# A change to a kernel

A Trainium2 kernel in raw Bass. Each change is traced through the code before it is run; then its result is given, and at the end why.

## The inputs

From the reference program:

~~~python
kernel_name = 'mk_gnn_ffn_d2_gnn_r16_b8f389'
~~~

The reference program's inputs, by name, type and shape:

~~~text
x: float32 [3125, 256]
src: int32 [100000]
dst: int32 [100000]
edge_weight: float32 [100000]
L0_gnn_weight: float32 [5, 256, 256]
L0_gnn_w_ih: float32 [768, 256]
L0_gnn_w_hh: float32 [768, 256]
L0_gnn_b_ih: float32 [768]
L0_gnn_b_hh: float32 [768]
L0_ffn_W1: float32 [256, 1024]
L0_ffn_b1: float32 [1024]
L0_ffn_Wg: float32 [1024, 8]
L0_ffn_bg: float32 [8]
L0_ffn_Wd: float32 [8, 1024, 256]
L0_ffn_bd: float32 [8, 256]
L1_gnn_W: float32 [8, 256, 32]
L1_gnn_a: float32 [8, 160]
L1_ffn_gate_w: float32 [256, 16]
L1_ffn_gate_b: float32 [16]
L1_ffn_w1: float32 [16, 256, 512]
L1_ffn_b1: float32 [16, 512]
L1_ffn_w2: float32 [16, 512, 256]
L1_ffn_b2: float32 [16, 256]
L1_ffn_gamma: float32 [256]
L1_ffn_beta: float32 [256]
~~~

## The kernel

This version passes the check below. Parts that the changes do not touch are left out, as marked.

~~~python
import numpy as np
import concourse.bass as bass
from concourse import mybir
from contextlib import ExitStack
F32 = mybir.dt.float32
I32 = mybir.dt.int32
BF = mybir.dt.bfloat16
ALU = mybir.AluOpType
ACT = mybir.ActivationFunctionType
AX = mybir.AxisListType.X
AXY = mybir.AxisListType.XY
N = 3125
NB = 25
# ... lines 14 to 25 left out
NG = 7
# ... lines 27 to 38 left out
        self.mem = mem
# ... lines 40 to 84 left out
HEAD = "const bf edges0 edges1 table zeros zeroed0 zeroed1 tails"
NZEROED = NG * 8
def head_sync(q, a, cn, eds, zt, s, ADS, r, ro):
    for h, m in enumerate(eds):
# ... lines 89 to 96 left out
    for h, m in enumerate(eds):
# ... lines 98 to 108 left out
    for h, AD in enumerate(ADS):
# ... lines 110 to 113 left out
def head_vector(v, cn, s, hbuf):
    v.memset(hbuf[0][:, 24, :], 0.0).then_inc(s["tails"].sem, 1)
# ... lines 116 to 124 left out
    for level in range(1, levels + 1):
# ... lines 126 to 135 left out
def halves(x, n, kind, block):
    h, full = block // 2, n // block * block
    out, alone = [], []
    if full:
        v = x[:, 0:full].rearrange("p (m b) -> p m b", b=block)
        lo, hi = v[:, :, 0:h], v[:, :, h:block]
        out.append((lo, hi[:, :, ::-1] if kind == "flip" else hi))
    over = n - full - h
    if over > 0 and kind == "flip":
        mid = full + h
        out.append((x[:, mid - over:mid], x[:, mid:mid + over][:, ::-1]))
        if over < h:
            alone.append(x[:, full:mid - over])
    elif over > 0:
        out.append((x[:, full:full + over], x[:, full + h:n]))
        if over < h:
            alone.append(x[:, full + over:full + h])
    elif n > full:
        alone.append(x[:, full:n])
# ... lines 155 to 157 left out
def like(buf, pairs):
    out, at = [], 0
    for a, b in pairs:
# ... lines 161 to 164 left out
        out.append(v if len(a.shape) == 2 else v.rearrange("p (m h) -> p m h", m=a.shape[1]))
# ... lines 166 to 174 left out
def turned(m, where, x, PS, bank):
    for k in range((m.J + 3) // 4):
        j0, j1 = 4 * k, min(4 * k + 4, m.J)
        n = j1 - j0
        if where == "toN":
            yield (j0, j1, x[:, 0:m.A * m.J].rearrange("p (a g) -> p g a", g=m.J)[:, j0:j1, :],
                   PS[:, bank + k, 0:n * 128].rearrange("p (g a) -> p g a", g=n)[:, :, 0:m.A])
        else:
            yield (j0, j1, x[0:m.A, j0 * 128:j1 * 128].rearrange("p (g e) -> p g e", g=n),
                   PS[0:m.A, bank + k, 0:n * 128].rearrange("p (g e) -> p g e", g=n))
# ... lines 185 to 189 left out
def turn_keys(v, m, PS, where, level, out):
    for j0, j1, dst, src in turned(m, where, out, PS, 0):
        ins = v.tensor_tensor(dst, src, sign_of(m, where, level, j0, j1), ALU.mult)
    return ins
def into(t, PS, part, ident):
    src, (bank, rows, cols) = part
# ... lines 196 to 199 left out
def edges_counts(m):
    return {"turned": m.turns + 1, "keys": m.sorts, "diff": m.sorts, "mask": m.sorts, "copied": m.sorts, "kt": m.turns,
# ... lines 202 to 217 left out
def weights_plan(m):
    out, n, turns, buf = [], 0, 0, 0
    for where, kind, block in network(m.levels):
        out.append((where, kind, block, n, turns, buf))
# ... lines 222 to 226 left out
def edges_gpsimd(g, m, s):
    for i, (where, kind, block, n, turns, buf) in enumerate(weights_plan(m)):
# ... lines 229 to 233 left out
        g.wait_ge(*s["turned"](turns + 1))
# ... lines 235 to 261 left out
def edges_tensor(t, m, s, PS, ident, r, ro):
    for i, (where, kind, block, n, turns, buf) in enumerate(weights_plan(m)):
# ... lines 264 to 266 left out
        t.wait_ge(*s["turned"](turns + 1))
        for part in turn_parts(m, where, m.K[i % NK], 0):
            ins = into(t, PS, part, ident)
# ... lines 270 to 273 left out
        for part in turn_parts(m, where, m.W["T" if where == "toN" else "N"][buf], 2):
            ins = into(t, PS, part, ident)
# ... lines 276 to 287 left out
def edges_scalar(c, m, loaded, s, PS, r, ro):
    c.wait_ge(*loaded)
    for where, kind, block, n, turns, buf in weights_plan(m):
        if where in ("toN", "toT"):
            c.wait_ge(*s["wt"](turns + 1))
            for j0, j1, dst, src in turned(m, where, m.W[where[2]][0], PS, 2):
# ... lines 294 to 306 left out
def edges_order(v, m, s, PS, plan, i):
    where, kind, block, n, turns, buf = plan[i]
    if i >= NK - 1 and not m.second:
        before = plan[i - NK + 2]
        v.wait_ge(*s["diff"](before[3]))
    if where in ("toN", "toT"):
        v.wait_ge(*s["kt"](turns + 1))
        turn_keys(v, m, PS, where, kind, m.K[(i + 1) % NK]).then_inc(s["turned"].sem, 1)
# ... lines 315 to 318 left out
    v.wait_ge(*s["turned"](turns + 1))
# ... lines 320 to 323 left out
        ins = v.tensor_tensor(hi, a, b, ALU.max)
    for x, y in zip(alone, still):
        ins = v.tensor_copy(y, x)
# ... lines 327 to 344 left out
        ins = v.copy_predicated(o, bc(masks[0].unsqueeze(2), list(o.shape)), w[:, :, ::-1, :])
# ... lines 346 to 350 left out
def edges_vector(v, m, hd, loaded, s, st, PS):
# ... lines 352 to 366 left out
    v.tensor_tensor(m.K[0][0:A, 0:Wd].rearrange("p (g e) -> p g e", g=m.J),
                    m.fs[0:A].rearrange("p (g e) -> p g e", g=m.J), signs, ALU.mult).then_inc(s["turned"].sem, 1)
# ... lines 369 to 397 left out
def cells_tensor(t, m, ed, s, es, PS, ident):
# ... lines 399 to 414 left out
    for part in turn_parts(ed, "toN", m.SX, 0):
        into(t, PS, part, ident)
    for part in turn_parts(ed, "toN", m.fa, 2):
        ins = into(t, PS, part, ident)
    ins.then_inc(s["back"].sem, 1)
def cells_scalar(c, m, ed, s, PS, SF):
    c.wait_ge(*s["back"](1))
    for j0, j1, dst, src in turned(ed, "toN", SF, PS, 0):
        c.activation(dst, src, ACT.Copy).then_inc(s["sf"].sem, 1)
def cells_vector(v, m, ed, cn, s, es, hd, st, PS, aidx):
# ... lines 425 to 475 left out
    for j0, j1, dst, src in turned(ed, "toN", aidx, PS, 2):
# ... lines 477 to 532 left out
LISTS = "step loaded counts counts_ps turned keys kt listed ends seg segs"
def lists_memory(ar):
# ... lines 535 to 558 left out
    beside = at + 2048 + 2560
    assert beside + 2560 <= ar.top
    m.early = [ar.mem[:, at + 512 * k:at + 512 * k + 512] for k in range(4)]
    m.early += [ar.mem[:, beside + 512 * k:beside + 512 * k + 512] for k in range(5)]
# ... lines 563 to 569 left out
def lists_store(q, m, s, SEGD):
    q.wait_ge(*s["ends"](1))
    for k, row in enumerate((0, T2 * 128 + 1)):
# ... lines 573 to 584 left out
def level_at(l, q):
    step = listed_at(l, q)
    if step is not None and 1 <= step - LEVELS_AT <= LAST_LEVEL + 1:
# ... lines 588 to 607 left out
def lists_turn(t, m, s, PS, ident, turn):
    level, back = turn // 2 + 1, turn % 2
# ... lines 610 to 613 left out
    t.wait_ge(*s["turned"](1 + 2 * turn))
    parts = list(turn_parts(m, "toT" if back else "toN", m.K[i % 2], 0))
    for h in range(2):
        for src, (_, rows, cols) in parts[4 * h:4 * h + 4]:
# ... lines 618 to 623 left out
def lists_first(v, m, cn, s, st, PS):
    A, K = m.A, m.K
# ... lines 626 to 668 left out
    v.tensor_tensor(K[0][0:A].rearrange("p (g e) -> p g e", g=m.J), K[1][0:A].rearrange("p (g e) -> p g e", g=m.J),
                    bc(m.sgt[0:A, 0, :].unsqueeze(2), [A, m.J, 128]), ALU.mult).then_inc(s["turned"].sem, 1)
def lists_compare(v, m, s, i, n, halves_turned, where, kind, block):
    P, C = sized(m, where)
    v.wait_ge(*s["turned"](halves_turned + 1))
# ... lines 674 to 679 left out
        ins = v.tensor_tensor(hi, a, b, ALU.max)
    for x, y in zip(alone, still):
        ins = v.tensor_copy(y, x)
# ... lines 683 to 689 left out
def lists_level(v, m, cn, s, PS, level):
    i, n, turn = steps_until(level)
    for where, steps in (("toN", level), ("toT", 7)):
        for h in range(2):
            v.wait_ge(*s["kt"](2 * turn + h + 1))
            turn_half(v, m, cn, PS, where, level, m.K[(i + 1) % 2], HALF_BANKS[h], h).then_inc(s["turned"].sem, 1)
# ... lines 696 to 709 left out
    st.mark(v.tensor_copy(L.blkw.rearrange("p (u k j) -> p j k u", k=4, j=4),
                          m.blkf.rearrange("p (j k u) -> p j k u", j=4, k=4)))
def lists_last(v, m, L, s, st, PS):
    v.wait_ge(*s["keys"](NSORT))
    st.mark(v.tensor_copy(m.ti, m.K[(NSORT + NTURN) % 2][0:104]))
    v.wait_ge(st.sem, st.n)
    st.mark(v.tensor_single_scalar(m.tj, m.ti, 4095, ALU.bitwise_and))
    st.mark(v.tensor_single_scalar(m.ti, m.ti, 12, ALU.logical_shift_right))
    v.wait_ge(st.sem, st.n)
    st.mark(v.tensor_copy(m.tf, m.tj))
    st.mark(v.tensor_copy(m.seg, m.ti))
    v.wait_ge(st.sem, st.n)
    st.mark(v.tensor_single_scalar(m.tj, m.ti, 127, ALU.bitwise_and))
    st.mark(v.tensor_scalar(m.tf, m.tf, float(N), None, ALU.is_ge))
    v.wait_ge(st.sem, st.n)
    v.scalar_tensor_tensor(m.seg, m.tf, 5000.0, m.seg, ALU.mult, ALU.add).then_inc(s["seg"].sem, 1)
    st.mark(v.tensor_copy(m.tg, m.tj))
    v.wait_ge(st.sem, st.n)
    st.mark(v.scalar_tensor_tensor(L.slT[0:104], m.tf, 128.0, m.tg, ALU.mult, ALU.add))
    v.wait_ge(st.sem, st.n)
    v.wait_ge(*s["seg"](1))
    for h in range(2):
        _, _, dst, src = half_turned(m, "toN", m.ki, PS, HALF_BANKS[h], h)
        v.wait_ge(*s["kt"](2 * NTURN + h + 1))
        v.tensor_copy(dst, src).then_inc(s["turned"].sem, 1)
    v.wait_ge(*s["turned"](2 * NTURN + 3))
    v.wait_ge(st.sem, st.n)
    st.mark(v.tensor_single_scalar(m.ib, m.ki, 4095, ALU.bitwise_and))
    v.wait_ge(st.sem, st.n)
    st.mark(v.tensor_copy(m.df, m.ib))
    st.mark(v.tensor_scalar(m.ki, m.ki, 12, 127, ALU.logical_shift_right, ALU.bitwise_and))
    v.wait_ge(st.sem, st.n)
    st.mark(v.tensor_copy(m.sl, m.ki))
    st.mark(v.tensor_scalar(L.nsl, m.df, float(N), -128.0, ALU.is_ge, ALU.mult))
    st.mark(v.tensor_scalar(m.df, m.df, float(N - 1), None, ALU.min))
    v.wait_ge(st.sem, st.n)
    st.mark(v.tensor_tensor(L.nsl, L.nsl, m.sl, ALU.subtract))
    v.tensor_copy(L.idxD, m.df).then_inc(s["listed"].sem, 1)
    v.wait_ge(*s["listed"](1))
    v.wait_ge(st.sem, st.n)
LN_SEMS = "ln_step ln_var ln_sd ln_nb y_v y_a"
def ln_memory(ar):
    m = Box()
    m.st, m.mv, m.sd, m.nb = ar.mk(NB, 6), ar.mk(NB, 2), ar.mk(NB), ar.mk(NB)
    return m
def ln_by_scalar(b):
    return b % 5 in (1, 3)
def ln_ready(s, b):
    n = sum(ln_by_scalar(k) == ln_by_scalar(b) for k in range(b + 1))
    return s["y_a" if ln_by_scalar(b) else "y_v"](n)
def ln_vector(v, m, s, dst, src):
    for b in range(NB):
        v.bn_stats(m.st[:, b, :], src[:, b, :]).then_inc(s["ln_step"].sem, 1)
    for b in range(NB):
        v.wait_ge(*s["ln_step"](b + 1))
        v.bn_aggr(m.mv[:, b, :], m.st[:, b, :]).then_inc(s["ln_var"].sem, 1)
    v.wait_ge(*s["ln_sd"](1))
    v.reciprocal(m.sd, m.sd).then_inc(s["ln_step"].sem, 1)
    v.wait_ge(*s["ln_step"](NB + 1))
    v.scalar_tensor_tensor(m.nb, m.mv[:, :, 0], -1.0, m.sd, ALU.mult, ALU.mult).then_inc(s["ln_nb"].sem, 1)
    for b in range(NB):
        if not ln_by_scalar(b):
            v.tensor_scalar(dst[:, b, :], src[:, b, :], m.mv[:, b, 0:1], m.sd[:, b:b + 1],
                            ALU.subtract, ALU.mult).then_inc(s["y_v"].sem, 1)
def ln_scalar(c, m, s, dst, src, epsc):
    c.wait_ge(*s["ln_var"](NB))
    c.activation(m.sd, m.mv[:, :, 1], ACT.Sqrt, bias=epsc).then_inc(s["ln_sd"].sem, 1)
    c.wait_ge(*s["ln_nb"](1))
    for b in range(NB):
        if ln_by_scalar(b):
            c.activation(dst[:, b, :], src[:, b, :], ACT.Identity, bias=m.nb[:, b:b + 1],
                         scale=m.sd[:, b:b + 1]).then_inc(s["y_a"].sem, 1)
NPAN = 3
LAST = NG - 1
class Item:
    def __init__(self, l, q, outs, k, f=None):
        self.l, self.q, self.outs, self.k, self.f = l, q, outs, k, f
def in_items(lo, hi):
    n = (hi - lo + 4) // 5
    size = (hi - lo + n - 1) // n
# ... lines 790 to 797 stand in the diff
def planned():
    ring, gathers, parts, beside, behind = [], {}, [], {}, {}
    def put(item):
        ring.append(item)
        return len(ring) - 1
    def part(q, items, banks):
        parts.append(Part(q, items, banks, all(x.q != q for x in parts)))
        return len(parts) - 1
    f = 0
    for q in range(NG):
        at = []
        for k, outs in enumerate(first_items(q)):
            at.append(put(Item(0, q, outs, k, f)))
            f += 1
# ... lines 812 to 823 stand in the diff
    return ring, gathers, parts, beside, behind
# ... lines 825 to 830 stand in the diff
    return GATHERS[l, q][-1] + 1
def evicted(n, banks):
    return max([0] + [k + 1 for k in range(n) if set(PARTS_EARLY[k].banks) & set(banks)])
ROUNDS = (LN_SEMS + " x w wt wi_ps wi wi_out wi_in panel0 panel1 panel2 more0 more1 summed stored0 stored1 stored2 panel_used agg_a agg_v ht_ps ht rz_ps nn_ps rz_read "
          "nn_read rz_sig n_in n_tanh h_new brz g_step tail gathered part")
def load_rows(q, dst, src, sem):
    q.dma_start(dst[:, 0:24, :], src[0:3072, :].rearrange("(b p) d -> p b d", p=128)).then_inc(sem, 16)
    q.dma_start(dst[0:TAIL, 24, :], src[3072:N, :]).then_inc(sem, 16)
def rounds_sync(q, a, m, s, hd, ADS, lm, li, SEGD, du, ce, WID):
    q.wait_ge(*s["wi"](PRODUCTS))
    for l in range(1, 5):
        q.dma_start(WID[l - 1], m.products[l].rearrange("p f n -> p (f n)")).then_inc(s["wi_out"].sem, 16)
    q.wait_ge(*s["wi_out"](64))
    q.wait_ge(*hd["tails"](1))
    load_rows(q, m.hbuf[0], a["x"], s["x"].sem)
    q.dma_start(m.whh[:, :, :], a["w_hhT"].rearrange("(k p) n -> p k n", p=128)).then_inc(s["w"].sem, 16)
    q.dma_start(m.brz, spread(a["b_ih"][0:512])).then_inc(s["w"].sem, 16)
    q.dma_start(m.bt, spread(a["b_hh"][0:512])).then_inc(s["w"].sem, 16)
    q.dma_start(m.bin_, spread(a["b_ih"][512:768])).then_inc(s["w"].sem, 16)
    q.dma_start(m.bhn, spread(a["b_hh"][512:768])).then_inc(s["w"].sem, 16)
    of_first, of_second = (AD[0:ASIZE, :].rearrange("(q p n) o -> q p (n o)", q=NG, p=128) for AD in ADS)
    def sides(matrix, dst, i):
        x = LOADS[i]
        w, n = cols_of(x.q), len(x.outs)
        b = block_at(x.outs[-1])
        src = matrix[x.q, :, b * 512:(b + n) * 512]
        if w == slice(0, 512):
            return src, dst.rearrange("p a b -> p (a b)")[:, 0:n * 512]
        return src.rearrange("p (a b) -> p a b", a=n)[:, :, w], sub_panel(dst, x)
    def panel(i):
        src, dst = sides(of_first, m.pan[i % NPAN], i)
        q.dma_start(dst, src).then_inc(s[f"panel{i % NPAN}"].sem, 16)
    def more(i):
        x = LOADS[i]
        if x.k == 0:
            for n in range(2):
                q.wait_ge(ce[f"scattered{n}"].sem, due[n][x.q])
        src, dst = sides(of_second, m.more[x.f % 2], i)
        q.dma_start(dst, src).then_inc(s[f"more{x.f % 2}"].sem, 16)
    def keep(i):
        dst, src = sides(of_first, m.pan[i % NPAN], i)
        q.dma_start(dst, src).then_inc(s[f"stored{i % NPAN}"].sem, 16)
    def products(l):
        q.dma_start(m.WI[l % 2].rearrange("p f n -> p (f n)"), WID[l - 1]).then_inc(s["wi_in"].sem, 16)
    q.wait_ge(*ce["due"](2))
    due = [[q.value_load(du.due[n][0:1, r:r + 1], min_val=16 * CGRP, max_val=LANDED[1][n]) for r in range(NG)] for n in range(2)]
    for n in range(2):
        q.wait_ge(*ce[f"first{n}"](LANDED[0][n]))
    for i in range(NPAN):
        panel(i)
    q.wait_ge(*s["ht"](NB))
    q.wait_ge(*s["brz"](1))
    for i in range(2):
        more(i)
    for i, x in enumerate(LOADS):
        ahead = LOADS[i + 2] if i + 2 < NPANELS else x
# ... lines 887 to 893 stand in the diff
        if x.l in (1, 2, 3) and x.k == 0 and x.q == 3:
            q.wait_ge(*s["nn_ps"](NB * x.l))
            products(x.l + 1)
        if i == GATHERS[2, 0][0]:
            q.wait_ge(*s["agg_v"](2 * NG))
            q.wait_ge(*s["agg_a"](2 * NG))
            lists_sync(q, a, lm, li)
        if i + NPAN < NPANELS:
            q.wait_ge(*s["panel_used"](i + 1))
# ... lines 903 to 910 stand in the diff
    if n <= 5:
        return buffer[:, 0:n, w]
    return buffer.rearrange("p a b -> p (a b)")[:, 0:n * 128].rearrange("p (a b) -> p a b", a=n)
def rounds_tensor_first(t, m, s, PS, ident):
    for b in range(NB):
        t.wait_ge(*ln_ready(s, b))
        if b >= 2:
            t.wait_ge(*s["ht"](b - 1))
        for f in range(2):
            ins = t.transpose(PS[:, 6 + b % 2, f * 128:(f + 1) * 128], m.hbuf[0][:, b, f * 128:(f + 1) * 128], ident)
        ins.then_inc(s["ht_ps"].sem, 1)
def rounds_tensor(t, m, cn, s, PS, lm, li):
    ident = cn.ident
    t.wait_ge(*s["ht"](NB))
# ... lines 925 to 941 stand in the diff
            if q < NG:
                rounds_gather(t, m, s, PS, l, q, ident, lm, li, level)
                if q and listed_at(l, q - 1) == KEYS:
                    lists_count(t, lm, cn, li, PS)
            if q >= 1:
# ... lines 947 to 960 stand in the diff
def rounds_products(t, m, PS, h, banks, i, o, start, stop):
    x = LOADS[i]
    w, b = cols_of(x.q), block_at(o)
    pan = sub_panel(m.pan[i % NPAN], x)
    for f in range(2):
        ins = t.matmul(PS[:, banks[f], w], lhsT=h[:, b, f * 128:(f + 1) * 128], rhs=pan[:, x.outs[-1] - o, :],
                       start=start, stop=stop)
    return ins
def rounds_part(t, m, s, PS, n, q):
    part = PARTS_EARLY[n]
    if part.banks == (0, 1):
        t.wait_ge(*s["agg_a"](q + 1))
        t.wait_ge(*s["agg_v"](q + 1))
    else:
        t.wait_ge(*s["rz_read"](24 if q == LAST else 4 * q + 4))
    t.wait_ge(*s["part"](evicted(n, part.banks)))
    first, last = part.items[0][1][0], part.items[-1][1][-1]
    for i, outs in part.items:
        if LOADS[i].f is None:
            t.wait_ge(*s[f"panel{i % NPAN}"](16 * (i // NPAN + 1)))
        for o in outs:
# ... lines 982 to 991 stand in the diff
            t.wait_ge(*s["agg_a"](q))
            t.wait_ge(*s["agg_v"](q))
            t.wait_ge(*s["part"](evicted(issued, (0, 1))))
        for o in LOADS[i].outs:
            ins = rounds_products(t, m, PS, m.hbuf[0], (0, 1), i, o, o == first, o == last)
        if q == LAST:
            if i == at[-1]:
                ins.then_inc(s["gathered"].sem, 1)
        elif i not in early:
            ins.then_inc(s["panel_used"].sem, 1)
# ... lines 1002 to 1012 stand in the diff
    for k, i in enumerate(at):
        t.wait_ge(*s[f"panel{i % NPAN}"](16 * (i // NPAN + 1)))
        if k == 0:
            t.wait_ge(*s["agg_a"](l * NG + q))
            t.wait_ge(*s["agg_v"](l * NG + q))
        for o in LOADS[i].outs:
            t.wait_ge(*s["h_new"](NB * (l - 1) + o + 1))
            ins = rounds_products(t, m, PS, m.hbuf[l % 2], (0, 1), i, o, o == first, o == last)
        ins.then_inc(s["panel_used"].sem, 1)
        if k == 0 and level:
            t.wait_ge(*s["rz_read"](NB * l + 4 * (q - 1)))
            lists_turn(t, lm, li, PS, ident, 2 * level - 2)
        if k == 2 and level and level <= LAST_LEVEL:
            lists_turn(t, lm, li, PS, ident, 2 * level - 1)
        if l > 1 and q == 0 and k < 2:
            rounds_turn(t, m, s, PS, l - 1, NB - 2 + k, ident)
    if l == 1 and q == 0:
        rounds_turn(t, m, s, PS, 0, NB - 1, ident)
def rounds_gates(t, m, s, PS, l, o):
    i, b = NB * l + o, block_at(o)
    (at, n), r = place_of(o), i % 2
    ag = m.aggT[o // 4 % 2]
    t.wait_ge(*s["ht"](i + 1))
    if l:
        t.wait_ge(*s["wi_in"](16 * l))
    else:
        t.wait_ge(*s["wi"](PRODUCTS))
    if i >= 2:
        t.wait_ge(*s["rz_read"](i - 1))
        t.wait_ge(*s["nn_read"](i - 1))
    rz = PS[0:n, 2 + r, :]
    for f in range(2):
        t.matmul(rz, lhsT=ag[:, f, at:at + n], rhs=m.WI[l % 2][:, f, 0:512], start=(f == 0), stop=False)
    for f in range(2):
        ins = t.matmul(rz, lhsT=m.hT[:, b, f, 0:n], rhs=m.whh[:, f, 0:512], start=False, stop=(f == 1))
    ins.then_inc(s["rz_ps"].sem, 1)
    for f in range(2):
        t.matmul(PS[0:n, 4 + r, 0:256], lhsT=ag[:, f, at:at + n], rhs=m.WI[l % 2][:, f, 512:768],
                 start=(f == 0), stop=(f == 1))
    for f in range(2):
        ins = t.matmul(PS[0:n, 4 + r, 256:512], lhsT=m.hT[:, b, f, 0:n], rhs=m.whh[:, f, 512:768],
                       start=(f == 0), stop=(f == 1))
    ins.then_inc(s["nn_ps"].sem, 1)
def rounds_turn(t, m, s, PS, l, o, ident):
    i, b = NB * l + o, block_at(o)
    n = rows_of(b)
    t.wait_ge(*s["h_new"](i + 1))
    t.wait_ge(*s["ht"](NB + i))
    for f in range(2):
        ins = t.transpose(PS[:, 6, f * 128:f * 128 + n], m.hbuf[(l + 1) % 2][0:n, b, f * 128:(f + 1) * 128],
                          ident[0:n, 0:n])
    ins.then_inc(s["ht_ps"].sem, 1)
def rounds_scalar(c, m, s, PS, epsc):
    ln_scalar(c, m.ln, s, m.hbuf[0], m.hbuf[0], epsc)
    for b in range(NB):
        c.wait_ge(*s["ht_ps"](b + 1))
        c.activation(m.hT[:, b, :, :], two(PS[:, 6 + b % 2, 0:256]), ACT.Copy).then_inc(s["ht"].sem, 1)
    def turned(l, o):
        i, b = NB * l + o, block_at(o)
        n = rows_of(b)
        c.wait_ge(*s["ht_ps"](NB + i + 1))
        c.activation(m.hT[:, b, :, 0:n], two(PS[:, 6, 0:256])[:, :, 0:n], ACT.Copy).then_inc(s["ht"].sem, 1)
    def evict(l, q):
        w = cols_of(q)
        if l or q < LAST:
            c.wait_ge(*s["panel_used"](used(l, q)))
        else:
            c.wait_ge(*s["gathered"](1))
        if l * NG + q >= 2:
            c.wait_ge(*s["nn_ps"](gates_until(l, q - 2)))
        c.activation(m.aggT[q % 2][:, 0, w], PS[:, 0, w], ACT.Copy).then_inc(s["agg_a"].sem, 1)
    def gates(l, q):
        for o in outs_of(q):
            i = NB * l + o
            n, r = rows_of(block_at(o)), i % 2
            zr, t3 = m.rz[r][0:n], m.nn[r][0:n]
            c.wait_ge(*s["rz_read"](i + 1))
# ... lines 1090 to 1098 stand in the diff
    for l in range(1, 5):
        for q in range(NG + 1):
            if q < NG and l > 1:
                evict(l, q)
            if q >= 1:
                gates(l, q - 1)
        if l < 4:
            turned(l, NB - 1)
def gates_until(l, q):
    if q < 0:
        l, q = l - 1, q + NG
    return NB * l + min(4 * q + 4, NB)
def rounds_vector_first(v, m, s):
    v.memset(m.hbuf[1][:, 24, :], 0.0).then_inc(s["tail"].sem, 1)
    v.wait_ge(*s["w"](80))
    v.tensor_tensor(m.brz, m.brz, m.bt, ALU.add).then_inc(s["brz"].sem, 1)
    v.wait_ge(*s["x"](32))
    ln_vector(v, m.ln, s, m.hbuf[0], m.hbuf[0])
    v.wait_ge(*s["brz"](1))
def rounds_vector(v, m, s, PS, cn, lm, L, li, lst):
    st = Steps(s["g_step"].sem)
    v.wait_ge(*s["tail"](1))
    def evict(l, q):
        w = cols_of(q)
        if l or q < LAST:
            v.wait_ge(*s["panel_used"](used(l, q)))
        else:
            v.wait_ge(*s["gathered"](1))
        if l * NG + q >= 2:
            v.wait_ge(*s["nn_ps"](gates_until(l, q - 2)))
        if l != 1:
            v.tensor_copy(m.aggT[q % 2][:, 1, w], PS[:, 1, w]).then_inc(s["agg_v"].sem, 1)
            return
        if q == 0:
            v.wait_ge(*s["part"](len(PARTS_EARLY)))
        for f, name in enumerate(("agg_a", "agg_v")):
            v.tensor_tensor(m.aggT[q % 2][:, f, w], PS[:, f, w], m.early[q][f][:, w], ALU.add).then_inc(s[name].sem, 1)
    def part(n):
        x = PARTS_EARLY[n]
        w = cols_of(x.q)
        v.wait_ge(*s["panel_used"](x.items[-1][0] + 1))
        if not x.fresh:
            v.wait_ge(*s["part"](n))
        for f in range(2):
            early = m.early[x.q][f][:, w]
            if x.fresh:
                ins = v.tensor_copy(early, PS[:, x.banks[f], w])
            else:
                ins = v.tensor_tensor(early, early, PS[:, x.banks[f], w], ALU.add)
        ins.then_inc(s["part"].sem, 1)
    for f in range(5):
        rounds_sum(v, m, s, f)
    for q in range(NG):
        firsts = [LOADS[i].f for i in GATHERS[0, q + 1]] if q < LAST else []
        evict(0, q)
        if 0 < q < LAST:
            part(BESIDE[q])
        for k, o in enumerate(outs_of(q)):
            rounds_update(v, m, s, PS, st, 0, o)
            if firsts and not BEHIND_OF[q] and k in (1, 2):
                rounds_sum(v, m, s, firsts.pop(0))
        for n in BEHIND_OF[q]:
            if n == BEHIND_OF[q][-1]:
                for _ in range(2):
                    rounds_sum(v, m, s, firsts.pop(0))
            part(n)
        for f in firsts:
            rounds_sum(v, m, s, f)
    part(BESIDE[LAST])
    for l in range(1, 5):
        for q in range(NG + 1):
            if q < NG:
                evict(l, q)
            if q >= 1:
                for o in outs_of(q - 1):
                    rounds_update(v, m, s, PS, st, l, o)
            step, level = listed_at(l, q), level_at(l, q)
            if step == KEYS:
                lists_first(v, lm, cn, li, lst, PS)
            elif step == BLOCKS:
                lists_blocks(v, lm, L, cn, lst)
                lists_within(v, lm, li, range(1, 5))
            elif step == WITHIN:
                lists_within(v, lm, li, range(5, 8))
            elif level and level <= LAST_LEVEL:
                lists_level(v, lm, cn, li, PS, level)
            elif level:
                lists_last(v, lm, L, li, lst, PS)
def rounds_sum(v, m, s, f):
    i = FIRSTS[f]
    pan, more = sub_panel(m.pan[i % NPAN], LOADS[i]), sub_panel(m.more[f % 2], LOADS[i])
    v.wait_ge(*s[f"panel{i % NPAN}"](16 * (i // NPAN + 1)))
    v.wait_ge(*s[f"more{f % 2}"](16 * (f // 2 + 1)))
    v.tensor_tensor(pan, pan, more, ALU.add).then_inc(s["summed"].sem, 1)
def rounds_update(v, m, s, PS, st, l, o):
# ... lines 1194 to 1196 left out
    h0, h1 = m.hbuf[l % 2][0:n, b, :], m.hbuf[(l + 1) % 2][0:n, b, :]
# ... lines 1198 to 1214 left out
def residual_sync(q, a, X, ro, s, h, hs):
    q.wait_ge(*ro["panel_used"](NPANELS))
# ... lines 1217 to 1254 left out
        ins = t.matmul(PS[:, 2 + lo // 512, 0:hi - lo], lhsT=cn.ones, rhs=oh[:, lo:hi], start=True, stop=True)
# ... lines 1256 to 1323 left out
        ins = t.matmul(PS[:, bank, 0:2 * m.NT], lhsT=m.R[0:n, b, :], rhs=m.T2[0:n, b, :, :].rearrange("p k t -> p (k t)"),
                       start=(chunk == 0 and b == 0), stop=(chunk == chunks - 1 and b == NB - 1))
# ... lines 1326 to 1384 left out
def hidden_tensor(t, m, s, PS, ident):
    for q in range(NG):
        n = len(blocks_of(q)) * 128
        HT = m.HTs[q % 2]
        for j, b in enumerate(blocks_of(q)):
# ... lines 1390 to 1414 left out
        for j, b in enumerate(blocks_of(q)):
# ... lines 1416 to 1428 left out
def hidden_scalar(c, m, s, PS, epsc):
    ln_scalar(c, m.ln, s, m.Y, m.X, epsc)
    for q in range(NG):
        n = len(blocks_of(q)) * 128
        for j, b in enumerate(blocks_of(q)):
# ... lines 1434 to 1598 left out
def nodes_memory(ar, early):
# ... lines 1600 to 1616 left out
    top, ar.top = ar.top, early
# ... lines 1618 to 1721 left out
def nodes_coefficients(v, m, s, st):
# ... lines 1723 to 1729 left out
    for i, coef in enumerate((cS, cD)):
# ... lines 1731 to 1836 left out
def logits_tensor(t, m, nd, L, cn, s, PS, pregs):
    parts = nd.H3.rearrange("p b n -> p (b n)")
    def weigh(p):
# ... lines 1840 to 1844 left out
        ins = t.matmul(PS[:, 7, 0:256], lhsT=nd.A[:, 120 - a:248 - a], rhs=m.x[p % NXD], start=(p % 16 == 0), stop=False)
        if p % 16 == 15:
            t.wait_ge(*s["zd"](p + 1))
            t.wait_ge(*s["zs"](2 * u + 2))
            for z in (m.Zs[u % 2], m.Zd[u % 2]):
                for i in range(2):
                    ins = t.matmul(PS[:, 7, i * 128:i * 128 + 128], lhsT=z[:, i * 128:i * 128 + 128], rhs=cn.ident,
                                   start=False, stop=(z is m.Zd[u % 2] and i == 1))
        ins.then_inc(s["lin_ps"].sem, 1)
    for n in range(NP2 + 5):
        if n < NP2:
# ... lines 1856 to 1869 left out
            for f in range(2):
                for part in range(3):
                    t.matmul(PS[:, bank, f * 256:f * 256 + 256], lhsT=parts[:, bass.ds(at * 99 + (part * NROW + 8 + f * 128), 128)],
                             rhs=slots, start=False, stop=(f == 1 and part == 2))
# ... lines 1874 to 1876 left out
            own = parts[:, bass.ds(at * 99, 3 * NROW)].rearrange("p (t n) -> p t n", t=3)[:, :, 0:8]
# ... lines 1878 to 2005 left out
PARTS = [*range(12, 12 - NSUB, -1), *range(13 - NSUB)]
# ... lines 2007 to 2015 left out
def maxima_tensor(t, m, fr, nd, s, last, PS, ident):
# ... lines 2017 to 2019 left out
    for k, x in enumerate((last, fr.head, fr.whole, nd.PEN[:, 0:1])):
        ins = t.transpose(PS[0:1, 0, k * 128:(k + 1) * 128], x, ident)
# ... lines 2022 to 2024 left out
        ins = t.transpose(PS[:, 1, k:k + 1], m.back[0:1, k, :], ident[0:1, 0:1])
    ins.then_inc(s["carry_ps"].sem, 1)
    for k, part in enumerate(PARTS):
# ... lines 2028 to 2030 left out
        for j in range(4):
            g = 4 * part + j
            ins = t.transpose(PS[:, 2 + k % 4, j * 128:(j + 1) * 128], nd.MX[:, g * 128:(g + 1) * 128], ident)
        ins.then_inc(s["back_ps"].sem, 1)
def maxima_scalar(c, m, nd, s, PS):
    for k in range(14):
# ... lines 2037 to 2043 left out
        if k:
            part = PARTS[k - 1]
            c.wait_ge(*s["back_ps"](k))
            c.activation(nd.lin[:, 4 * part:4 * part + 4, :, :].rearrange("p g a h -> p (g a h)"),
                         PS[:, 2 + (k - 1) % 4, :], ACT.Copy).then_inc(s["lin"].sem, 1)
def subtracted(e, nd, part):
    x = slice(512 * part, 512 * part + 512)
# ... lines 2051 to 2055 left out
def maxima_vector(v, m, nd, s, st, PS):
    LAST, HEAD, WHOLE, LINK = range(4)
# ... lines 2058 to 2071 left out
    st.mark(v.tensor_tensor_scan(t3[:, 1:129], t1[:, 0:128], e[:, LAST, :], -BIG, ALU.add, ALU.max))
# ... lines 2073 to 2110 left out
def weight_parts(n):
    lo, hi, out = 8 * n, min(8 * n + 8, 2 * NPAIR), []
    while lo < hi:
        end = min(hi, lo // 52 * 52 + 52)
        out.append((lo, end))
# ... lines 2116 to 2132 left out
def lin_ready(s, i):
    return s["lin"](max(PARTS.index(part) for part in range((2 * i % 52 + 1) // 4 + 1)) + 1 if i < NWAVE else 13)
# ... lines 2135 to 2204 left out
                         scale=-1.0).then_inc(s["on"].sem, 1)
# ... lines 2206 to 2441 left out
        ins = t.matmul(PS[:, 2 + lo // 512, 0:min(512, n - lo)], lhsT=cn.ones, rhs=m.G[:, lo:min(lo + 512, n)], start=False,
                       stop=True)
# ... lines 2444 to 2486 left out
                         ALU.add).then_inc(s["before"].sem, 1)
# ... lines 2488 to 2720 left out
def finish_vector(v, m, f, s, PS):
    lo, groups = 0, 0
    for b in range(NB):
        n = rows_of(b)
        for k, gate in enumerate((m.wa, m.ew)):
# ... lines 2726 to 2757 left out
class Signals:
# ... lines 2759 to 2766 left out
    def twice(self, counts, first, before):
        if first is None:
            return {name: Signal(self.fresh(name), 0) for name in counts}
        return {name: Signal(first[name].sem, before[name]) for name in counts}
    def again(self, used, names):
        return {name: Signal(used[old].sem, count) for name, (old, count) in names.items()}
    def stage(self, counts, indirect=(), keep=()):
        out = {}
        at = [sum((name in indirect) == kind for name in keep) for kind in (False, True)]
        for name, n in counts.items():
            if n is None:
# ... lines 2778 to 2781 left out
            while k >= len(pool):
                pool.append([self.fresh("indirect" if kind else "stage"), 0])
# ... lines 2784 to 2787 left out
def program(nc, a, out):
    ctx = ExitStack()
    with ctx:
        v, c, t, g, q = nc.vector, nc.scalar, nc.tensor, nc.gpsimd, nc.sync
        engines = (v, c, t, g, q)
        mem = ctx.enter_context(nc.sbuf_tensor("mem", [128, MEMW], F32))
        PS = ctx.enter_context(nc.psum_tensor("PS", [128, 8, 512], F32))
# ... lines 2795 to 2813 left out
        cn.ident, cn.iota, cn.lowt, cn.upt, cn.ones = (cn.cst[:, i, :] for i in range(5))
# ... lines 2815 to 2830 left out
        r.hbuf = [ar.mk(NB, D)]
# ... lines 2832 to 2836 left out
        r.WI.append(ar.mk(2, 768))
        r.bt = ar.mk(512)
        r.ln = ln_memory(ar)
        wide = r.hbuf[0].rearrange("p b d -> p (b d)")
# ... lines 2841 to 2844 left out
        r.more = [ar.mk(5, 512)]
# ... lines 2846 to 2848 left out
        r.more.append(lm.room)
        late_top = ar.top
        r.hbuf.append(ar.mk(NB, D))
# ... lines 2852 to 2859 left out
        halves_of = [*lm.early, *(rest[:, 512 * k:512 * k + 512] for k in range(3))]
        r.early = [halves_of[2 * k:2 * k + 2] for k in range(6)]
        r.early.append([ar.mk(128) for _ in range(2)])
# ... lines 2863 to 2873 left out
        head_vector(v, cn, hd, r.hbuf)
# ... lines 2875 to 2879 left out
        for k, (ed, cm, SF, aidx) in enumerate(zip(eds, cms, SFS, AIDX)):
# ... lines 2881 to 2895 left out
        li = sg.stage(dict.fromkeys(LISTS.split()))
        due_vector(v, du, cms[1], cn, sc, PS)
        rounds_vector_first(v, r, ro)
        lst = Steps(li["step"].sem)
        rounds_vector(v, r, ro, PS, cn, lm, L, li, lst)
        rounds_sync(q, a, r, ro, hd, ADS, lm, li, SEGD, du, sc, WID)
        due_tensor(t, du, cn, sc, PS)
        rounds_tensor_first(t, r, ro, PS, cn.ident)
        rounds_tensor(t, r, cn, ro, PS, lm, li)
# ... lines 2905 to 2911 left out
        xm.X = r.hbuf[0]
# ... lines 2913 to 2917 left out
        residual_gpsimd(g, xm.X, ro, rs, r.hbuf[1])
        join([ro["h_new"](5 * NB), rs["x_new"](NB), li["segs"](48)])
# ... lines 2920 to 2999 left out
def constants():
# ... lines 3001 to 3019 left out
    return {
# ... lines 3021 to 3024 left out
        **{f"c_sgn1_{h}": np.stack([np.where(np.arange(A * J) >> k & 1, 0xBF80, 0x3F80) for k in range(n)]).astype(np.uint16)
           for h, (A, J, n) in enumerate(PIECES)},
        **{f"c_sgt1_{h}": signs(A, J) for h, (A, J, _) in enumerate(PIECES)}, "c_sgt2": signs(104, 8),
# ... lines 3028 to 3044 left out
def arrays_of(i):
    c = np.ascontiguousarray
    g = {k: np.asarray(v) for k, v in i.items()}
# ... lines 3048 to 3064 left out
    return {k: c(v) for k, v in (r | constants()).items()}
def kernel(**inputs):
# ... lines 3067 to 3070 left out
    aps = {k: nc.dram_tensor(k, v.shape, mybir.dt.from_np(v.dtype), kind="ExternalInput").ap() for k, v in arrays.items()}
# ... lines 3072 to 3075 left out
~~~

## The check

Each version is built for the chip and then run in the instruction-level simulator with its race detector on. The run must end, and the outputs must be finite and agree with the reference within bounds. A version can fail by a data race, a semaphore race, a deadlock, NaN or inf, wrong values, a read of memory that it has not written, or a refusal by the build. The simulator fills memory that was never written with NaN and refuses most reads of bytes that still belong to an earlier tile.

## Change 1, to the kernel above

~~~diff
--- before.py
+++ after.py
@@ -790,8 +790,9 @@
     return [range(a, min(a + size, hi)) for a in range(lo, hi, size)]
 def first_items(q):
     return [range(20, 25), range(0, 20)] if q == LAST else in_items(0, NB)
-BEHIND = {4: ((0, 0, 20), (1, 4, 20), (2, 8, 20)),
-          5: ((0, 20, 24), (1, 20, 24), (2, 20, 24), (3, 12, 24), (4, 16, 24), (5, 20, 24))}
+BEHIND = {3: ((0, 0, 8),),
+          4: ((0, 8, 20), (1, 4, 20), (2, 8, 20), (3, 12, 20), (4, 16, 20)),
+          5: ((0, 20, 24), (1, 20, 24), (2, 20, 24), (3, 20, 24), (4, 20, 24), (5, 20, 24))}
 class Part:
     def __init__(self, q, items, banks, fresh):
         self.q, self.items, self.banks, self.fresh = q, items, banks, fresh
@@ -812,12 +813,12 @@
         gathers[0, q] = at
         if q:
             early = [(i, [o for o in ring[i].outs if o < 4 * q]) for i in at]
-            beside[q] = part(q, [x for x in early if x[1]], (3, 7) if q == LAST else (2, 3))
+            beside[q] = part(q, [x for x in early if x[1]], (3, 7))
         jobs = BEHIND.get(q, ())
         behind[q] = []
         for e, (p, lo, hi) in enumerate(jobs):
             items = [(put(Item(0, p, outs, k)), list(outs)) for k, outs in enumerate(in_items(lo, hi))]
-            behind[q].append(part(p, items, (2, 3) if (len(jobs) - 1 - e) % 2 == 0 else (0, 1)))
+            behind[q].append(part(p, items, (3, 7) if (len(jobs) - 1 - e) % 2 == 0 else (0, 1)))
     for l in range(1, 5):
         for q in range(NG):
             gathers[l, q] = [put(Item(l, q, outs, k)) for k, outs in enumerate(in_items(24, 25) if l == 1 else in_items(0, NB))]
@@ -825,6 +826,7 @@
 LOADS, GATHERS, PARTS_EARLY, BESIDE, BEHIND_OF = planned()
 NPANELS = len(LOADS)
 FIRSTS = [i for i, x in enumerate(LOADS) if x.f is not None]
+EARLY_MORE = {max(GATHERS[0, q + 1][0] - 4, GATHERS[0, q][-1]): GATHERS[0, q + 1][0] for q in BEHIND}
 def kept(i):
     return 16 * sum(k % NPAN == i % NPAN for k in FIRSTS if k <= i)
 def used(l, q):
@@ -887,7 +889,7 @@
         if x.f is not None:
             q.wait_ge(*s["summed"](x.f + 1))
             keep(i)
-        if ahead.f is not None and ahead.k:
+        if ahead.f is not None and ahead.k and not (ahead.k == 1 and BEHIND.get(ahead.q - 1)):
             more(i + 2)
         if i == FIRSTS[-1]:
             products(1)
@@ -903,8 +905,11 @@
             if x.f is not None:
                 q.wait_ge(*s[f"stored{i % NPAN}"](kept(i)))
             panel(i + NPAN)
-        if ahead.f is not None and not ahead.k:
+        if ahead.f is not None and not ahead.k and not BEHIND.get(ahead.q - 1):
             more(i + 2)
+        if i in EARLY_MORE:
+            more(EARLY_MORE[i])
+            more(EARLY_MORE[i] + 1)
     lists_store(q, lm, li, SEGD)
 def sub_panel(buffer, x):
     w, n = cols_of(x.q), len(x.outs)
@@ -925,17 +930,15 @@
     t.wait_ge(*s["w"](80))
     issued = 0
     for q in range(NG):
-        rounds_first(t, m, s, PS, q, issued)
+        rounds_first(t, m, s, PS, q, issued, ident)
         if q and q < LAST:
             issued += 1
-        t.wait_ge(*s["part"](evicted(issued, (2, 3))))
-        rounds_panel(t, m, s, PS, 0, q, ident, li, None)
+        rounds_panel(t, m, s, PS, 0, q, ident, li, None, evicted(issued, (2, 3)))
         if q == LAST:
             rounds_part(t, m, s, PS, BESIDE[q], q)
         for n in BEHIND_OF[q]:
             rounds_part(t, m, s, PS, n, q)
             issued += 1
-    rounds_turn(t, m, s, PS, 0, NB - 2, ident)
     for l in range(1, 5):
         for q in range(NG + 1):
             level = level_at(l, q - 1) if q else None
@@ -947,14 +950,16 @@
                 rounds_panel(t, m, s, PS, l, q - 1, ident, li, level)
 def outs_of(p):
     return range(4 * p, min(4 * p + 4, NB))
-def rounds_panel(t, m, s, PS, l, p, ident, li, level):
+def rounds_panel(t, m, s, PS, l, p, ident, li, level, parts=0):
     t.wait_ge(*s["agg_v"](NG * l + p + 1))
     t.wait_ge(*s["agg_a"](NG * l + p + 1))
     if level:
         t.wait_ge(*li["turned"](turned_until(level)))
-    for o in outs_of(p):
+    for k, o in enumerate(outs_of(p)):
+        if k == 1 and parts:
+            t.wait_ge(*s["part"](parts))
         rounds_gates(t, m, s, PS, l, o)
-        if o and l < 4 and o < NB - 1:
+        if o and 0 < l < 4 and o < NB - 1:
             rounds_turn(t, m, s, PS, l, o - 1, ident)
 def turned_until(level):
     return 1 + 4 * min(level, LAST_LEVEL) + (2 if level > LAST_LEVEL else 0)
@@ -982,10 +987,13 @@
             t.wait_ge(*s["h_new"](o + 1))
             ins = rounds_products(t, m, PS, m.hbuf[1], part.banks, i, o, o == first, o == last)
         ins.then_inc(s["panel_used"].sem, 1)
-def rounds_first(t, m, s, PS, q, issued):
+def rounds_first(t, m, s, PS, q, issued, ident):
     at = GATHERS[0, q]
     early = dict(PARTS_EARLY[BESIDE[q]].items) if 0 < q < LAST else {}
     first, last = LOADS[at[0]].outs[0], LOADS[at[-1]].outs[-1]
+    if q == LAST:
+        for o in outs_of(q - 1):
+            rounds_turn(t, m, s, PS, 0, o, ident)
     for k, i in enumerate(at):
         t.wait_ge(*s["summed"](LOADS[i].f + 1))
         if k == 0 and q:
@@ -1002,11 +1010,13 @@
         else:
             if k == 0:
                 t.wait_ge(*s["rz_read"](4 * q))
-                t.wait_ge(*s["part"](evicted(issued, (2, 3))))
+                t.wait_ge(*s["part"](evicted(issued, (3, 7))))
             for o in early[i]:
                 t.wait_ge(*s["h_new"](o + 1))
-                ins = rounds_products(t, m, PS, m.hbuf[1], (2, 3), i, o, o == 0, o == 4 * q - 1)
+                ins = rounds_products(t, m, PS, m.hbuf[1], (3, 7), i, o, o == 0, o == 4 * q - 1)
             ins.then_inc(s["panel_used"].sem, 1)
+        if 0 < q < LAST and k < 4:
+            rounds_turn(t, m, s, PS, 0, 4 * q - 4 + k, ident)
 def rounds_gather(t, m, s, PS, l, q, ident, lm, li, level):
     at = GATHERS[l, q]
     first, last = LOADS[at[0]].outs[0], LOADS[at[-1]].outs[-1]
@@ -1090,9 +1100,11 @@
             c.activation(zr, zr, ACT.Sigmoid).then_inc(s["rz_sig"].sem, 1)
             c.wait_ge(*s["n_in"](i + 1))
             c.activation(t3, t3, ACT.Tanh).then_inc(s["n_tanh"].sem, 1)
-            if o and l < 4:
+            if o and 0 < l < 4:
                 turned(l, o - 1)
     for q in range(NG):
+        for o in outs_of(q - 1) if q else ():
+            turned(0, o)
         evict(0, q)
         gates(0, q)
     turned(0, NB - 1)
~~~

### Trace

1. The hunks, in order:
   - `BEHIND`: work split over q = 3, 4, 5.
   - `planned`: early parts on banks (3, 7) instead of (2, 3); (0, 1) still alternates.
   - New `EARLY_MORE`: moves two `more` loads per stage.
   - `rounds_sync`: two `more` calls gated off, two calls added.
   - `rounds_tensor`: the `part` wait goes into `rounds_panel`; the `NB - 2` turn is removed.
   - `rounds_panel`: the wait is at k == 1; layer 0 turns are dropped.
   - `rounds_first`: layer 0 turns (bank 6, `ht_ps`) are added; early products use (3, 7).
   - `rounds_scalar`: layer 0 `turned` moves before `evict(0, q)`.

2. Ring numbering. The first items are 0-4, 5-9, 10-14, 15-19 for q = 0..3. `BEHIND[3]` (0,0,8) gives 20, 21. q = 4 is 22-26. `BEHIND[4]` gives 27-29, 30-33, 34-36, 37-38, 39. q = 5 is 40-44, `BEHIND[5]` is 45-50, and q = 6 is 51, 52. Each p gets every o below 24 exactly once: p = 0 takes 0-8, 8-20, 20-24; p = 3 takes 0-12 beside, then 12-20, 20-24; p = 4 takes 0-16, 16-20, 20-24. Layer 1 adds o = 24. The sources are ready: behind q = 4 the highest o is 19, and `outs_of(4)` ends at 19. Sums are complete.

3. Parts are 0, 1, 2 beside; 3 behind q = 3 on (3,7); 4 beside; 5-9 on (3,7), (0,1), (3,7), (0,1), (3,7); 10 beside; 11-16 starting at (0,1) and ending at (3,7); 17 beside LAST. Part 3 is the first of p = 0, so `fresh` holds and `early[0]` is copied, not added to. Later p = 0 parts wait `s["part"](n)`.

4. Can a gate write bank 3 before a part there is read? Gates use `PS[0:n, 2 + r, :]` with r = o % 2 in layer 0, and each panel starts at o = 4q, so k = 0 is bank 2 and k = 1 is bank 3. The k == 1 wait is `evicted(issued, (2, 3))`: at q = 4 that is part(5), which includes beside part 4. Vector runs `part(BESIDE[q])` after `evict` and before any update, so it needs no gate. At q = 6 only o = 24 exists, on bank 2, and the absent wait costs nothing. Layer 1 opens with i = 25 on bank 3; its `agg_v(NG + 1)` follows Vector's wait for all 18 parts. Closed.

5. The opposite direction: a part writing bank 3 while rz is being read. `rounds_part` waits `rz_read(4q + 4)`, or 24 at LAST, where o = 23 is the last bank 3 gate. `rounds_first` waits `rz_read(4 * q)` and `evicted(issued, (3, 7))`. Bank 7 was used by `rounds_tensor_first`; `rounds_tensor` opens with `ht(NB)`, so those reads are over. The Trainium skill's PSUM page says collisions go by bank and quadrant, and every shared bank here changes hands behind such a wait.

6. Does `start` in one group clear another's bits? The gather group is open in 0, 1, the early group in 3, 7, and the turns write 6. The skill's PSUM page confines the cleared zero region to the output's bank, so the groups stay apart.

7. Turns. q = 1..5 issue o = 4q-4+k for k = 0..3, which is 0..19; each of those stages has five items, so k reaches 3. q = 6 issues 20..23, and the unchanged line in `rounds_gather` issues 24. Scalar consumes `outs_of(q - 1)` for q = 1..6, then `turned(0, NB - 1)`: the same order, with counts `ht_ps` 26..50. Each turn waits `ht(NB + i)`, so bank 6 has been emptied. No o is lost or doubled.

8. Could Scalar waiting in `turned` before `evict(0, q)` lock the engines? At q = 1, PE's item 5 needs agg(1), already given by `evict(0, 0)`, and summed(6), given by Vector after updates that need only `gates(0, 0)`, which Scalar has finished. Turn 0 needs h_new(1) and ht(25). At q = 6 the four turns come before the gather and need h_new(24) and ht(45..48), from `turned(0, 19)` at q = 5 onward. The evictions come later in PE order, so no cycle forms.

9. Is `hT` overwritten while a gate still needs it? The turn of o follows h_new(o + 1), which follows that o's gate; layer 1's gate waits ht(NB + o + 1). `hbuf[1]`, the source, is next written in layer 2. That closes it.

10. `EARLY_MORE` is {19: 22, 36: 40, 47: 51}. At i = 19, `summed(20)` has been waited, so buffers f % 2 for f = 20 and 21 (predecessors 18, 19) are free. At 36, f = 25, 26 follow summed(25), waited at i = 26. At 47, f = 30, 31 follow summed(30), waited at i = 44. Items 22, 23, 40, 41, 51, 52 are skipped by both gated calls, so none is loaded twice; items 24-26 and 42-44 load as usual. The k == 0 call still waits `scattered`.

11. Vector at q = 3 sums f = 20, 21 before part 3. Panel 23 is loaded at i = 20 after panel_used(21), which is item 20, needing evicted(3) = 3, already done. Sum f = 22 (item 24) needs panel_used(22), item 21. Item 25 needs panel_used(23), so PE must use item 22; its early products wait part(4), and part 3 comes before sum 22 in Vector's order. At q = 4, panel 41 needs item 38 (part 8), evicted before the sums; at q = 5, panel 52 needs item 49 (part 15), likewise. No deadlock shows.

12. Do behind items read stored sums? Item 20 is loaded at i = 17, and items 0-4's `stored` waits were passed by i = 4. Item 39 is loaded at i = 36, with 22-26 waited by i = 26. Item 50 is loaded at i = 47, with 44 waited at i = 44. The DRAM read follows the full completion count.

13. `early[0]` is now written one stage sooner, at q = 3. Its neighbour `lm.early[2]` in the same row list is already written at q = 1; the other tenants of that memory are in left-out lines, and no printed line conflicts. `NPANELS` grows by one, and consumers index by i % NPAN.

14. Forecast: the riskiest new access is the k = 1 gate on bank 3 after an early part, closed by the moved `part` wait. The delayed turns keep order through `ht` and `ht_ps`. No fault was found; the version should pass.

Verdict before the run: it passes the check (chance of passing: 86 in 100).

### Result

The version passed the check. It also gave the right result on a Trainium2 chip.

## Why change 1 passed

A near version failed with a data race:

~~~text
RaceCondition: Single-core race (core 0)
WRITE(mem) without proper synchronization with prior op READ(mem) which is DVE instruction #1428, but this WRITE is only synchronized with DVE instructions through #1427. The current op is SDMA packets on HWDGE queue of SP (qSPDynamicHW) engines 0,1,2,3,4,5,6,7,8,9,10,11,12,13,14,15 (#208 on engine 0).
Prior Instruction I-8001 : DVE TensorTensor wait:S[more1_28]>=160 out=[dt.float32@mem_set+47365:[[53200, 128], [1, 2560]]] in=[dt.float32@mem_set+47365:[[53200, 128], [1, 2560]], dt.float32@mem_set+23281:[[53200, 128], [1, 2560]]] op=AluOpType.add  update:S[summed_29]++1
[cut]
~~~

From that version to this one:

~~~diff
--- before.py
+++ after.py
@@ -827,4 +827,5 @@
 NPANELS = len(LOADS)
 FIRSTS = [i for i, x in enumerate(LOADS) if x.f is not None]
+EARLY_MORE = {max(GATHERS[0, q + 1][0] - 4, GATHERS[0, q][-1]): GATHERS[0, q + 1][0] for q in BEHIND}
 def kept(i):
     return 16 * sum(k % NPAN == i % NPAN for k in FIRSTS if k <= i)
@@ -907,7 +908,7 @@
         if ahead.f is not None and not ahead.k and not BEHIND.get(ahead.q - 1):
             more(i + 2)
-        if i + 4 < NPANELS and LOADS[i + 4].f is not None and not LOADS[i + 4].k and BEHIND.get(LOADS[i + 4].q - 1):
-            more(i + 4)
-            more(i + 5)
+        if i in EARLY_MORE:
+            more(EARLY_MORE[i])
+            more(EARLY_MORE[i] + 1)
     lists_store(q, lm, li, SEGD)
 def sub_panel(buffer, x):
~~~

`more(i)` has no wait of its own on the sums, so its place in the SP loop must come after a `summed` wait covering the sum that last read the same `m.more[x.f % 2]`.

The tight case is the load for q = 4. `BEHIND[3]` adds only items 20 and 21, so the next first items are 22 and 23, with f = 20 and 21. They reuse the buffers of f = 18 and 19, which are items 18 and 19. The near version issued both calls when `LOADS[i + 4]` was item 22, at i = 18. There `q.wait_ge(*s["summed"](x.f + 1))` covers only summed(19), so `more(i + 5)` overwrote buffer 1 while item 19's sum might still read it.

The message fits: the DVE add waits `S[more1_28]>=160`, which is 16 * (19 // 2 + 1), so f = 19, and the write is ordered only through the previous DVE instruction. The writing DMA is likely `more(23)`; its operand is not shown.

`max(GATHERS[0, q + 1][0] - 4, GATHERS[0, q][-1])` gives max(18, 19) = 19, after summed(20). The other two keys stay 36 and 47, where the sums concerned were waited at i = 26 and i = 44. The rule comes from the code; the message confirms it.

The trace in hindsight. The forecast was right. Step 10 decided it: it derived the keys 19, 36 and 47, named f = 18 and 19 as predecessors of f = 20 and 21, and closed the reuse with summed(20). Step 14 nevertheless ranked the k = 1 gate on bank 3 as the riskiest access; the near run put the thin margin at step 10's load. Step 13 left the other tenants of the memory under `lm.early` to left-out lines; the pass settles that for the check, and the given chip run produced the right result.

To carry over. When loads into alternating buffers are moved ahead in a ring by a fixed item distance, find for each load the last reader of its buffer and check that the wait covering that reader is already passed, above all where few items separate the two stages.
